# A change to a kernel

A Trainium2 kernel in Tile for eight cores. Each change is traced through the code before it is run; then its result is given, and at the end why.

## The inputs

From the reference program:

~~~python
kernel_name = 'mk_sandwich_d1_jaxref_r8_185eba'
~~~

The reference program's inputs, by name, type and shape, before any split over the cores:

~~~text
L0_attn_x: bfloat16 [8, 512, 128]
L0_attn_ln1_w: bfloat16 [128]
L0_attn_Wq: bfloat16 [128, 128]
L0_attn_Wk: bfloat16 [128, 128]
L0_attn_Wv: bfloat16 [128, 128]
L0_attn_rel_bias: bfloat16 [32, 16]
L0_attn_scale: bfloat16 [16]
L0_attn_Wo: bfloat16 [128, 128]
L0_attn_ln2_w: bfloat16 [128]
L0_attn_W1: bfloat16 [128, 512]
L0_attn_W2: bfloat16 [512, 128]
L0_ffn_router_w: bfloat16 [8, 128]
L0_ffn_gate_w: bfloat16 [8, 352, 128]
L0_ffn_up_w: bfloat16 [8, 352, 128]
L0_ffn_down_w: bfloat16 [8, 128, 352]
~~~

## The kernel

This version passes the check below.

~~~python
import math
from contextlib import ExitStack
import ml_dtypes
import numpy as np
from concourse import bass, mybir
from concourse.libnrt import (
    PhysicalAddress,
    get_dma_mask_from_physical,
    logical_to_physical_core_id,
)
BF = mybir.dt.bfloat16
F32 = mybir.dt.float32
AF = mybir.ActivationFunctionType
ALU = mybir.AluOpType
AX = mybir.AxisListType
ET = mybir.EngineType
CORES = ("core_a", "core_b", "hbm")
NSYNC = mybir.DependencyInfo(mybir.DependencyClass.NoSync, mybir.DependencyReason.DATA)
def input_shard_spec():
    return {
        "L0_attn_x": (CORES, None, None),
        "L0_ffn_gate_w": (CORES, None, None),
        "L0_ffn_up_w": (CORES, None, None),
        "L0_ffn_down_w": (CORES, None, None),
    }
def _bucket(d):
    if d < 16:
        return d
    return min(16 + int(np.float32(np.log(np.float32(d) / np.float32(16))) / np.float32(math.log(8.0)) * np.float32(16)), 31)
C_ID, C_BLK, C_SEL0, C_MASK = 0, 128, 256, 384
C_END = 388
def _consts():
    a = np.zeros((128, C_END), np.float32)
    p = np.arange(128)
    a[p, C_ID + p] = 1.0
    a[:, C_BLK:C_BLK + 128] = (p[:, None] // 8 == p[None, :] // 8)
    for c in range(4):
        a[:, C_MASK + c] = (p // 8) % 4 == c
    a[:, C_SEL0] = 1.0
    b = np.zeros((32, 256), np.float32)
    for i in range(256):
        b[_bucket(i + 1), i] += 1.0
        b[31, i] -= 1.0
    return [v.astype(ml_dtypes.bfloat16) for v in (a, b)]
def kernel(tc, ins, outs):
    nc = tc.nc
    x = ins["L0_attn_x"]
    out = outs[0]
    ca, cb = _consts()
    ca_d = nc.inline_tensor(ca, name="ca_d")
    cb_d = nc.inline_tensor(cb, name="cb_d")
    def raw(i):
        return i.ins if hasattr(i, "ins") else i
    def dep(frm, to):
        tc.add_manual_dep(raw(frm), raw(to).name, NSYNC, reason="order")
    es = ExitStack()
    with es:
        cp = es.enter_context(tc.sbuf_pool(name="cp", bufs=1))
        wk = es.enter_context(tc.sbuf_pool(name="wk", bufs=2))
        pp = es.enter_context(tc.sbuf_pool(name="pp", bufs=8))
        dr = es.enter_context(tc.tile_pool(name="dr", bufs=1, space=bass.MemoryType.DRAM))
        es2 = ExitStack()
        ps_m = es2.enter_context(tc.psum_pool(name="ps_m", bufs=3))
        ps_s = es2.enter_context(tc.psum_pool(name="ps_s", bufs=2))
        ps_y = es2.enter_context(tc.psum_pool(name="ps_y", bufs=1))
        misc = [ps_m]
        def mtile(shape, dt=F32):
            return misc[0].tile(shape, dt, name="mm", tag="m")
        mine = cp.tile([128, 1152], BF, name="mine")
        every = cp.tile([128, 8, 1152], BF, name="every")
        gb = [cp.tile([128, 8, 256], BF, name=f"gb{h}") for h in range(2)]
        tcc = es.enter_context(tc.collective(replica_groups=[list(range(8))], shared_outs=[every[:], gb[0][:], gb[1][:]], sems=3))
        nc.scalar.preload_act_table_set("natural_log_exp_and_others")
        xs = cp.tile([128, 4, 128], BF, name="xs")
        nc.sync.dma_start(out=xs[:].rearrange("p (h t) d -> p h (t d)", h=2), in_=x[0, :, :].rearrange("(h p t) d -> p h (t d)", h=2, t=2))
        sc32 = cp.tile([32, 16], BF, name="sc32")
        nc.scalar.dma_start(out=sc32[:], in_=ins["L0_attn_scale"][:].partition_broadcast(32))
        relb = cp.tile([32, 16], BF, name="relb")
        nc.scalar.dma_start(out=relb[:], in_=ins["L0_attn_rel_bias"][:, :])
        cst = cp.tile([128, C_END], BF, name="cst")
        nc.sync.dma_start(out=cst[:], in_=ca_d[:, :])
        oh = cp.tile([32, 256], BF, name="oh")
        nc.sync.dma_start(out=oh[:], in_=cb_d[:, :])
        wqkv = cp.tile([128, 3, 128], BF, name="wqkv")
        ln1 = cp.tile([128, 1], BF, name="ln1")
        sch = cp.tile([128, 1], BF, name="sch")
        nc.gpsimd.dma_start(out=ln1[:], in_=ins["L0_attn_ln1_w"][:].unsqueeze(1))
        nc.gpsimd.dma_start(out=wqkv[:, 0, :], in_=ins["L0_attn_Wq"][:, :])
        nc.gpsimd.dma_start(out=wqkv[:, 1, :], in_=ins["L0_attn_Wk"][:, :])
        nc.gpsimd.dma_start(out=sch[:], in_=ins["L0_attn_scale"][:].unsqueeze(1).broadcast_to([16, 8]))
        nc.gpsimd.dma_start(out=wqkv[:, 2, :], in_=ins["L0_attn_Wv"][:, :])
        ga = cp.tile([128, 3, 128], BF, name="ga")
        ua = cp.tile([128, 3, 128], BF, name="ua")
        da = cp.tile([128, 352], BF, name="da")
        wo = cp.tile([128, 128], BF, name="wo")
        w1 = cp.tile([128, 512], BF, name="w1")
        w2 = cp.tile([128, 4, 128], BF, name="w2")
        ln2 = cp.tile([128, 1], BF, name="ln2")
        rw = cp.tile([8, 128], BF, name="rw")
        fm = cp.tile([128, 8], F32, name="fm")
        eps6 = cp.tile([128, 1], F32, name="eps6")
        halfm = cp.tile([128, 2], F32, name="halfm")
        vx = cp.tile([128, 4, 16, 9], BF, name="vx")
        fsb = cp.tile([16, 384], BF, name="fsb")
        fdr = dr.tile([16, 384], BF, name="fdr")
        ee = cp.tile([128, 16, 384], BF, name="ee")
        rbs = cp.tile([32, 16], F32, name="rbs")
        rbh = cp.tile([32, 2, 16], BF, name="rbh")
        st = cp.tile([128, 4, 6], F32, name="st")
        mv = cp.tile([128, 4, 2], F32, name="mv")
        vv = cp.tile([128, 2, 4], F32, name="vv")
        rab = cp.tile([128, 2, 4], F32, name="rab")
        xn = cp.tile([128, 4, 128], BF, name="xn")
        xl = cp.tile([128, 4, 128], F32, name="xl")
        xlb = cp.tile([128, 4, 128], BF, name="xlb")
        xnT = cp.tile([128, 512], BF, name="xnT")
        xr = cp.tile([128, 512], BF, name="xr")
        qn = cp.tile([128, 512], BF, name="qn")
        kn = cp.tile([128, 512], BF, name="kn")
        ktm = cp.tile([128, 4, 512], BF, name="ktm")
        ident = cst[:, C_ID:C_ID + 128]
        blk1 = cst[:, C_BLK:C_BLK + 128]
        perm = lambda a: a.rearrange("b (j c) -> b c j", c=4)
        fap = fdr[:]
        def rev(kb, n):
            a = xnT[:]
            return bass.AP(a.tensor, a.offset + kb * 128 + 127, [list(a.ap[0]), [128, n], [-1, 128]])
        def bns(hf):
            for t in range(2):
                nc.vector.bn_stats(out=st[:, hf * 2 + t, :], in_=xs[:, hf * 2 + t, :])
        def stats(hf):
            bns(hf)
            stats2(hf)
        def stats2(hf):
            for t in range(2):
                nc.vector.bn_aggr(out=mv[:, hf * 2 + t, :], in_=st[:, hf * 2 + t, :])
            h2 = slice(hf * 2, hf * 2 + 2)
            nc.vector.tensor_scalar(out=vv[:, 0, h2], in0=mv[:, h2, 1], scalar1=1.0 + 1e-6, scalar2=1e-11, op0=ALU.mult, op1=ALU.add)
            nc.vector.tensor_scalar(out=vv[:, 1, h2], in0=mv[:, h2, 1], scalar1=1e-5, scalar2=None, op0=ALU.add)
            nc.scalar.activation(out=vv[:, :, h2], in_=vv[:, :, h2], func=AF.Ln)
            nc.scalar.activation(out=rab[:, :, h2], in_=vv[:, :, h2], func=AF.Exp, scale=-0.5)
        def normx(hf):
            for t in range(2):
                b = hf * 2 + t
                nc.vector.tensor_scalar(out=xn[:, b, :], in0=xs[:, b, :], scalar1=mv[:, b, 0:1], scalar2=rab[:, 0, b:b + 1], op0=ALU.subtract, op1=ALU.mult)
            xnp = mtile([128, 2, 128], BF)
            for t in range(2):
                nc.tensor.transpose(out=xnp[:, t, :], in_=xn[:, hf * 2 + t, :], identity=ident)
            return xnp
        def evacx(hf, xnp):
            hs = slice(hf * 256, hf * 256 + 256)
            nc.vector.tensor_scalar(out=xnT[:, hs].rearrange("p (q t) -> p t q", t=2), in0=xnp[:], scalar1=fm[:, 4:5], scalar2=None, op0=ALU.mult)
        def proj(hf):
            hs = slice(hf * 256, hf * 256 + 256)
            qk = ps_s.tile([128, 2, 512], F32, name="ss", tag="s")
            nc.tensor.matmul(out=qk[:, 0, 0:256], lhsT=wqkv[:, 0, :], rhs=xnT[:, hs], start=True, stop=True)
            nc.tensor.matmul(out=qk[:, 0, 256:512], lhsT=wqkv[:, 1, :], rhs=rev(hf * 2, 2), start=True, stop=True)
            sq = wk.tile([128, 512], BF, name="sq")
            nc.scalar.activation(out=sq[:], in_=qk[:, 0, :], func=AF.Square)
            nc.tensor.matmul(out=qk[:, 1, :], lhsT=blk1, rhs=sq[:], start=True, stop=True)
            rr = wk.tile([128, 512], F32, name="rr")
            nc.scalar.activation(out=rr[:], in_=qk[:, 1, :], func=AF.Ln, bias=eps6[:])
            nc.scalar.activation(out=rr[:], in_=rr[:], func=AF.Exp, scale=-0.5)
            return qk, rr
        def qkn(hf, qk, rr):
            hs = slice(hf * 256, hf * 256 + 256)
            nc.vector.tensor_tensor(out=kn[:, hs], in0=qk[:, 0, 256:512], in1=rr[:, 256:512], op=ALU.mult)
            nc.vector.scalar_tensor_tensor(out=qn[:, hs], in0=qk[:, 0, 0:256], scalar=fm[:, 6:7], in1=rr[:, 0:256], op0=ALU.mult, op1=ALU.mult)
            for c in range(4):
                nc.vector.tensor_scalar(out=ktm[:, c, hs], in0=kn[:, hs], scalar1=fm[:, c:c + 1], scalar2=None, op0=ALU.mult)
        def vproj(hf):
            hs = slice(hf * 256, hf * 256 + 256)
            nc.vector.tensor_copy(out=xr[:, hs].rearrange("p (n k) -> p n k", n=2), in_=rev(hf * 2, 2))
            v_ps = mtile([128, 2, 128])
            for t in range(2):
                nc.tensor.matmul(out=v_ps[:, t, :], lhsT=xr[:, (hf * 2 + t) * 128:(hf * 2 + t + 1) * 128], rhs=wqkv[:, 2, :], start=True, stop=True)
            return v_ps
        def vevac(hf, v_ps):
            nc.vector.tensor_copy(out=vx[:, hf * 2:hf * 2 + 2, :, 0:8], in_=v_ps[:].rearrange("p k (h d) -> p k h d", h=16))
        ms_ = es.enter_context(tc.manual_schedule(engines={ET.DVE, ET.PE, ET.Activation}))
        if True:
            nc.vector.memset(eps6[:], 1e-6)
            nc.vector.memset(halfm[:], -0.5)
            nc.vector.memset(vx[:], 1.0)
            nc.vector.memset(fsb[:, 0:128], 0.0)
            stats(0)
            nc.vector.tensor_tensor(out=rbs[:].rearrange("b (c j) -> b c j", c=4), in0=perm(relb[:]), in1=perm(sc32[:]), op=ALU.mult)
            nc.vector.tensor_copy(out=rbh[:, 0, :], in_=rbs[:])
            nc.vector.tensor_tensor(out=rbh[:, 1, :], in0=rbs[:], in1=rbh[:, 0, :], op=ALU.subtract)
            fps = mtile([16, 256])
            for i in range(2):
                nc.tensor.matmul(out=fps[:], lhsT=rbh[:, i, :], rhs=oh[:], start=i == 0, stop=i == 1)
            nc.scalar.activation(out=fsb[:, 128:384], in_=fps[:], func=AF.Exp)
            nc.sync.dma_start(out=fdr[:], in_=fsb[:])
            for c in range(4):
                src = bass.AP(fap.tensor, fap.offset + c * 4 * 384, [[1, 128], [384, 4], [1, 256]])
                nc.sync.dma_start(out=ee[:, c * 4:c * 4 + 4, 0:256], in_=src)
                nc.gpsimd.tensor_copy(out=ee[:, c * 4:c * 4 + 4, 256:384], in_=ee[:, c * 4:c * 4 + 4, 0:128])
            xnp0 = normx(0)
            nc.vector.tensor_copy(out=fm[:, 4:5], in_=ln1[:])
            bns(1)
            evacx(0, xnp0)
            stats2(1)
            qk0, rr0 = proj(0)
            nc.vector.tensor_copy(out=fm[:, 0:4], in_=cst[:, C_MASK:C_MASK + 4])
            nc.vector.tensor_copy(out=fm[:, 6:7], in_=sch[:])
            xnp1 = normx(1)
            v0 = vproj(0)
            evacx(1, xnp1)
            vevac(0, v0)
            qkn(0, qk0, rr0)
            qk1, rr1 = proj(1)
            v1 = vproj(1)
            vevac(1, v1)
        kv1 = lambda: qkn(1, qk1, rr1)
        nc.gpsimd.dma_start(out=wo[:], in_=ins["L0_attn_Wo"][:, :])
        nc.gpsimd.dma_start(out=w1[:], in_=ins["L0_attn_W1"][:, :])
        nc.gpsimd.dma_start(out=w2[:], in_=ins["L0_attn_W2"][:, :].rearrange("(c p) d -> p c d", p=128))
        nc.gpsimd.dma_start(out=ln2[:], in_=ins["L0_attn_ln2_w"][:].unsqueeze(1))
        for t, n in ((ga, "gate_w"), (ua, "up_w")):
            w = ins["L0_ffn_" + n]
            nc.gpsimd.dma_start(out=t[:, 0:2, :], in_=w[0, 0:256, :].rearrange("(c p) h -> p c h", p=128))
            nc.gpsimd.dma_start(out=t[0:96, 2, :], in_=w[0, 256:352, :])
        nc.gpsimd.dma_start(out=da[:], in_=ins["L0_ffn_down_w"][0, :, :])
        nc.gpsimd.dma_start(out=rw[:], in_=ins["L0_ffn_router_w"][:, :])
        for t in range(4):
            nc.gpsimd.tensor_scalar(out=xl[:, t, :], in0=xs[:, t, :], scalar1=mv[:, t, 0:1], scalar2=rab[:, 1, t:t + 1], op0=ALU.subtract, op1=ALU.mult)
        nc.gpsimd.tensor_copy(out=xlb[:], in_=xl[:])
        nc.gpsimd.memset(mine[:, 1024:1152], 0.0)
        nc.gpsimd.memset(mine[:, 352:384], 0.0)
        nc.gpsimd.memset(mine[:, 736:768], 0.0)
        x1 = cp.tile([128, 4, 128], F32, name="x1")
        rT = cp.tile([128, 8], BF, name="rT")
        last_exp = []
        def weights():
            for i, t in ((0, ga), (1, ua)):
                wp = mtile([128, 384], BF)
                for c in range(3):
                    n = 128 if c < 2 else 96
                    nc.tensor.transpose(out=wp[:, c * 128:c * 128 + n], in_=t[0:n, c, :], identity=ident[0:n, 0:n])
                nc.vector.tensor_copy(out=mine[:, i * 384:i * 384 + 352], in_=wp[:, 0:352])
                yield
            wp = mtile([128, 384], BF)
            for c in range(3):
                n = 128 if c < 2 else 96
                nc.tensor.transpose(out=wp[0:n, c * 128:c * 128 + 128], in_=da[:, c * 128:c * 128 + n], identity=ident)
            nc.vector.tensor_copy(out=mine[:, 768:1024], in_=wp[:, 0:256])
            nc.vector.tensor_copy(out=mine[0:96, 1024:1152], in_=wp[0:96, 256:384])
            inc = tcc.remote_dma_broadcast_einops(every[:], mine[:], remote_sem=tcc.sems[0], repeat="R p f -> S p R f")
            tcc.wait_inc(tcc.sems[0], inc, acquire=[every[:]])
            yield
            nc.vector.tensor_copy(out=fm[:, 5:6], in_=ln2[:])
            rtp = mtile([128, 8], BF)
            nc.tensor.transpose(out=rtp[:], in_=rw[:], identity=ident[0:8, 0:8])
            nc.vector.tensor_copy(out=rT[:], in_=rtp[:])
            yield
        def ln_stats(srcs, tag):
            n = len(srcs)
            s6 = wk.tile([128, 2, 6], F32, name="s6" + tag)
            m2 = wk.tile([128, 2, 2], F32, name="m2" + tag)
            ve = wk.tile([128, 2], F32, name="ve" + tag)
            rs = wk.tile([128, 2], F32, name="rs" + tag)
            for t in range(n):
                nc.vector.bn_stats(out=s6[:, t, :], in_=srcs[t])
            for t in range(n):
                nc.vector.bn_aggr(out=m2[:, t, :], in_=s6[:, t, :])
            nc.vector.tensor_scalar(out=ve[:, 0:n], in0=m2[:, 0:n, 1], scalar1=1e-5, scalar2=None, op0=ALU.add)
            nc.gpsimd.tensor_tensor(out=rs[:, 0:n], in0=ve[:, 0:n], in1=halfm[:, 0:n], op=ALU.pow)
            return m2, rs
        R0 = (384, [(0, 0, 256, 0), (1, 128, 128, 256)])
        R1 = (512, [(0, 0, 256, 0), (1, 0, 256, 256)])
        R2 = (384, [(2, 0, 256, 0), (3, 128, 128, 256)])
        tiles = [(hf, w, parts, c, jp) for hf, (w, parts) in ((0, R0), (1, R1), (1, R2)) for c in range(4) for jp in range(2)]
        pts = {}
        sps = {}
        yps = {}
        first = {}
        def S(n):
            hf, w, parts, c, jp = tiles[n]
            sp = ps_s.tile([128, 2, 512], F32, name="ss", tag="s")
            sps[n] = sp
            q0 = hf * 256
            for (kb, qo, m, col) in parts:
                for jj in range(2):
                    j = jp * 2 + jj
                    nc.tensor.matmul(out=sp[:, jj, col:col + m], lhsT=ktm[32 * j:32 * j + 32, c, kb * 128:(kb + 1) * 128],
                                     rhs=qn[32 * j:32 * j + 32, q0 + qo:q0 + qo + m], start=True, stop=True, tile_position=(32 * j, 0))
        def EX(n):
            w = tiles[n][1]
            pt = pp.tile([128, 2, 512], BF, name="pt", tag="pt")
            pts[n] = pt
            last_exp[:] = [nc.scalar.activation(out=pt[:, :, :w], in_=sps[n][:, :, :w], func=AF.Exp)]
        def EM(n):
            hf, w, parts, c, jp = tiles[n]
            pt = pts[n]
            ei = c * 4 + jp * 2
            if w == 384:
                nc.vector.tensor_tensor(out=pt[:, :, 0:384], in0=pt[:, :, 0:384], in1=ee[:, ei:ei + 2, :], op=ALU.mult)
            else:
                nc.vector.tensor_tensor(out=pt[:, :, 256:384], in0=pt[:, :, 256:384], in1=ee[:, ei:ei + 2, 128:256], op=ALU.mult)
        def acc_mm(hf, o, l, r):
            mm = nc.tensor.matmul(out=o, lhsT=l, rhs=r, start=hf not in first, stop=False, skip_group_check=True)
            if hf not in first:
                first[hf] = mm
            else:
                dep(mm, first[hf])
        def PV(n):
            hf, w, parts, c, jp = tiles[n]
            if hf not in yps:
                yps[hf] = ps_y.tile([128, 2, 16, 9], F32, name="yp", tag="yp")
            for (kb, qo, m, col) in parts:
                for b in range(m // 128):
                    for jj in range(2):
                        h = 4 * (jp * 2 + jj) + c
                        acc_mm(hf, yps[hf][:, qo // 128 + b, h, :], pts[n][:, jj, col + b * 128:col + (b + 1) * 128], vx[:, kb, h, :])
            if n == 7:
                for kb in range(4):
                    acc_mm(0, yps[0][:, 0, :, :].rearrange("p h d -> p (h d)"), cst[:, C_SEL0:C_SEL0 + 128], vx[:, kb, :, :].rearrange("p h d -> p (h d)"))
        xhTs, lgs, mxs, dgs = {}, {}, {}, {}
        def post(hf):
            yp = yps[hf]
            b2 = slice(hf * 2, hf * 2 + 2)
            rd = wk.tile([128, 2, 16], F32, name="rd")
            nc.vector.reciprocal(out=rd[:], in_=yp[:, :, :, 8])
            yy = wk.tile([128, 2, 16, 8], BF, name="yy")
            nc.vector.tensor_tensor(out=yy[:], in0=yp[:, :, :, 0:8], in1=rd[:].unsqueeze(3).broadcast_to([128, 2, 16, 8]), op=ALU.mult)
            yield
            yt_ps = mtile([128, 256], BF)
            for t in range(2):
                nc.tensor.transpose(out=yt_ps[:, t * 128:(t + 1) * 128], in_=yy[:, t, :, :].rearrange("p h d -> p (h d)"), identity=ident)
            yT = wk.tile([128, 256], BF, name="yT")
            nc.vector.tensor_copy(out=yT[:], in_=yt_ps[:])
            yield
            y2t_ps = mtile([128, 256])
            for t in range(2):
                nc.tensor.matmul(out=y2t_ps[:, t:256:2], lhsT=xlb[:, hf * 2 + t, :], rhs=ident, start=t == 0, stop=False, skip_group_check=True)
            nc.tensor.matmul(out=y2t_ps[:], lhsT=wo[:], rhs=yT[:], start=False, stop=True, skip_group_check=True)
            y2T = wk.tile([128, 256], BF, name="y2T")
            nc.scalar.activation(out=y2T[:], in_=y2t_ps[:], func=AF.Copy, scale=fm[:, 5:6])
            o_ps = mtile([128, 2, 128])
            for t in range(2):
                nc.tensor.matmul(out=o_ps[:, t, :], lhsT=yT[:, t:256:2], rhs=wo[:], start=True, stop=True)
            yield
            hT = wk.tile([128, 4, 256], BF, name="hT")
            y2 = wk.tile([128, 2, 128], F32, name="y2")
            ssq = wk.tile([128, 2], F32, name="ssq")
            junk = wk.tile([128, 2, 128], F32, name="junk")
            r2 = wk.tile([128, 2], F32, name="r2")
            nc.vector.tensor_tensor(out=y2[:], in0=o_ps[:], in1=xl[:, b2, :], op=ALU.add)
            for t in range(2):
                nc.vector.scalar_tensor_tensor(out=junk[:, t, :], in0=y2[:, t, :], scalar=1.0 / 128, in1=y2[:, t, :], op0=ALU.mult, op1=ALU.mult, accum_out=ssq[:, t:t + 1])
            for g in range(2):
                h_ps = mtile([128, 2, 256])
                for i in range(2):
                    ch = g * 2 + i
                    nc.tensor.matmul(out=h_ps[:, i, :], lhsT=w1[:, ch * 128:(ch + 1) * 128], rhs=y2T[:], start=True, stop=True)
                if g == 1:
                    nc.scalar.activation(out=hT[:, g * 2:g * 2 + 2, :], in_=h_ps[:], func=AF.Relu)
                else:
                    nc.vector.tensor_scalar(out=hT[:, g * 2:g * 2 + 2, :], in0=h_ps[:], scalar1=0.0, scalar2=None, op0=ALU.max)
                yield
            nc.vector.tensor_scalar(out=ssq[:], in0=ssq[:], scalar1=1e-6, scalar2=None, op0=ALU.add)
            nc.gpsimd.tensor_tensor(out=r2[:], in0=ssq[:], in1=halfm[:], op=ALU.pow)
            aa = wk.tile([128, 2, 128], F32, name="aa")
            xm = wk.tile([128, 2, 128], F32, name="xm")
            xhl = wk.tile([128, 2, 2, 128], BF, name="xhl")
            lg = wk.tile([128, 2, 8], F32, name="lg")
            mx = wk.tile([128, 2, 8], F32, name="mx")
            xhT = wk.tile([128, 2, 2, 128], BF, name="xhT")
            xhTs[hf], lgs[hf], mxs[hf] = xhT, lg, mx
            z_ps = mtile([128, 2, 128])
            for t in range(2):
                for ch in range(4):
                    nc.tensor.matmul(out=z_ps[:, t, :], lhsT=hT[:, ch, t:256:2], rhs=w2[:, ch, :], start=ch == 0, stop=ch == 3)
            yield
            for t in range(2):
                nc.vector.scalar_tensor_tensor(out=aa[:, t, :], in0=z_ps[:, t, :], scalar=r2[:, t:t + 1], in1=y2[:, t, :], op0=ALU.mult, op1=ALU.add)
            m2, rs = ln_stats([aa[:, t, :] for t in range(2)], "a")
            yield
            for t in range(2):
                nc.vector.tensor_scalar(out=aa[:, t, :], in0=aa[:, t, :], scalar1=m2[:, t, 0:1], scalar2=None, op0=ALU.subtract)
            for t in range(2):
                nc.vector.scalar_tensor_tensor(out=x1[:, hf * 2 + t, :], in0=aa[:, t, :], scalar=rs[:, t:t + 1], in1=xs[:, hf * 2 + t, :], op0=ALU.mult, op1=ALU.add)
            m2, rs = ln_stats([x1[:, hf * 2 + t, :] for t in range(2)], "b")
            yield
            for t in range(2):
                nc.vector.tensor_scalar(out=xm[:, t, :], in0=x1[:, hf * 2 + t, :], scalar1=m2[:, t, 0:1], scalar2=None, op0=ALU.subtract)
            for t in range(2):
                nc.vector.tensor_scalar(out=xhl[:, t, 0, :], in0=xm[:, t, :], scalar1=rs[:, t:t + 1], scalar2=None, op0=ALU.mult)
            xht_ps = mtile([128, 2, 2, 128], BF)
            for t in range(2):
                nc.vector.scalar_tensor_tensor(out=xhl[:, t, 1, :], in0=xm[:, t, :], scalar=rs[:, t:t + 1], in1=xhl[:, t, 0, :], op0=ALU.mult, op1=ALU.subtract)
            for i in range(2):
                for t in range(2):
                    nc.tensor.transpose(out=xht_ps[:, i, t, :], in_=xhl[:, t, i, :], identity=ident)
            nc.vector.tensor_copy(out=xhT[:], in_=xht_ps[:])
            yield
            l_ps = mtile([128, 2, 8])
            for t in range(2):
                for i in range(2):
                    nc.tensor.matmul(out=l_ps[:, t, :], lhsT=xhT[:, i, t, :], rhs=rT[:], start=i == 0, stop=i == 1)
            nc.vector.tensor_copy(out=lg[:], in_=l_ps[:])
            for t in range(2):
                nc.vector.max(out=mx[:, t, :], in_=lg[:, t, :])
            dl = wk.tile([128, 2, 8], F32, name="dl")
            nc.vector.tensor_tensor(out=dl[:], in0=lg[:], in1=mx[:, :, 0:1].broadcast_to([128, 2, 8]), op=ALU.subtract)
            yield
            ex = wk.tile([128, 2, 8], F32, name="ex")
            th = wk.tile([128, 2, 8], F32, name="th")
            nc.scalar.activation(out=th[:], in_=dl[:], func=AF.Tanh, scale=0.5)
            dn = wk.tile([128, 2, 8], F32, name="dn")
            nc.vector.tensor_scalar(out=dn[:], in0=th[:], scalar1=-1.0, scalar2=1.0, op0=ALU.mult, op1=ALU.add)
            nc.vector.reciprocal(out=dn[:], in_=dn[:])
            nc.vector.scalar_tensor_tensor(out=ex[:], in0=th[:], scalar=1.0, in1=dn[:], op0=ALU.add, op1=ALU.mult)
            sm = wk.tile([128, 2], F32, name="sm")
            nc.vector.tensor_reduce(out=sm[:], in_=ex[:], axis=AX.X, op=ALU.add)
            mk = wk.tile([128, 2, 8], F32, name="mk")
            for t in range(2):
                nc.vector.scalar_tensor_tensor(out=mk[:, t, :], in0=lg[:, t, :], scalar=mx[:, t, 1:2], in1=ex[:, t, :], op0=ALU.is_ge, op1=ALU.mult)
            rsm = wk.tile([128, 2], F32, name="rsm")
            nc.vector.reciprocal(out=rsm[:], in_=sm[:])
            wts = wk.tile([128, 2, 8], BF, name="wts")
            nc.vector.tensor_tensor(out=wts[:], in0=mk[:], in1=rsm[:].unsqueeze(2).broadcast_to([128, 2, 8]), op=ALU.mult)
            dg = wk.tile([128, 2, 8, 128], BF, name="dg")
            dgs[hf] = dg
            for t in range(2):
                nc.gpsimd.affine_select(out=dg[:, t, :, :], in_=wts[:, t, :].unsqueeze(2).broadcast_to([128, 8, 128]), pattern=[[0, 8], [-1, 128]],
                                        compare_op=ALU.is_equal, fill=0.0, base=0, channel_multiplier=1)
            yield
        obs = [cp.tile([128, 2, 128], BF, name=f"ob{h}") for h in range(2)]
        def moe(hf):
            xr_ = xhTs[hf][:, 0, :, :].rearrange("p t k -> p (t k)")
            ob = obs[hf]
            acc = ps_a.tile([128, 2, 128], F32, name="acc")
            hhs = {}
            mos = {}
            mss = {}
            fst = {}
            def gu(p):
                g = ps_g.tile([128, 2, 256], F32, name="g")
                u = ps_u.tile([128, 2, 256], F32, name="u")
                ch = [((2 * p + i) // 3, (2 * p + i) % 3) for i in range(2)]
                for i, (e, c) in enumerate(ch):
                    nc.tensor.matmul(out=g[:, i, :], lhsT=every[:, e, c * 128:(c + 1) * 128], rhs=xr_, start=True, stop=True)
                for i, (e, c) in enumerate(ch):
                    nc.tensor.matmul(out=u[:, i, :], lhsT=every[:, e, 384 + c * 128:384 + (c + 1) * 128], rhs=xr_, start=True, stop=True)
                sg = wk.tile([128, 2, 256], BF, name="sg", bufs=4)
                nc.scalar.activation(out=sg[:], in_=g[:], func=AF.Silu)
                hh = wk.tile([128, 2, 256], BF, name="hh", bufs=5)
                hhs[p] = hh
                if p % 4 == 2:
                    ub = wk.tile([128, 2, 256], BF, name="ub", bufs=2)
                    nc.scalar.activation(out=ub[:], in_=u[:], func=AF.Copy)
                    nc.gpsimd.tensor_tensor(out=hh[:], in0=ub[:], in1=sg[:], op=ALU.mult)
                else:
                    nc.vector.tensor_tensor(out=hh[:], in0=u[:], in1=sg[:], op=ALU.mult)
            def mo(e, c):
                n = 128 if c < 2 else 96
                if c == 0:
                    mos[e] = ps_o.tile([128, 2, 128], F32, name="mo")
                q = e * 3 + c
                for t in range(2):
                    mm = nc.tensor.matmul(out=mos[e][:, t, :], lhsT=hhs[q // 2][0:n, q % 2, t * 128:(t + 1) * 128], rhs=every[0:n, e, 768 + c * 128:768 + (c + 1) * 128],
                                          start=(c == 0 and t == 0), stop=(c == 2), skip_group_check=True)
                    if c == 0 and t == 0:
                        fst[e] = mm
                    elif c == 0:
                        dep(mm, fst[e])
            def ms(e):
                m = wk.tile([128, 2, 128], BF, name="ms", bufs=8)
                mss[e] = m
                nc.scalar.activation(out=m[:], in_=mos[e][:], func=AF.Copy)
            def accu(e):
                for t in range(2):
                    mm = nc.tensor.matmul(out=acc[:, t, :], lhsT=dgs[hf][:, t, e, :], rhs=mss[e][:, t, :], start="a" not in fst, stop=(e == 7), skip_group_check=True)
                    if "a" not in fst:
                        fst["a"] = mm
                    elif e == 0:
                        dep(mm, fst["a"])
            for p in range(14):
                if p < 12:
                    gu(p)
                m = p - 2
                if m >= 0:
                    r, e0 = m % 3, 2 * (m // 3)
                    if r == 0:
                        mo(e0, 0)
                        mo(e0, 1)
                    elif r == 1:
                        mo(e0, 2)
                        ms(e0)
                    else:
                        mo(e0 + 1, 0)
                        mo(e0 + 1, 1)
                        mo(e0 + 1, 2)
                        ms(e0 + 1)
                        accu(e0)
                    if r == 0 and e0 > 0:
                        accu(e0 - 1)
                yield
            accu(7)
            yield
            un = wk.tile([128, 2, 128], F32, name="un")
            m2, rs = ln_stats([acc[:, t, :] for t in range(2)], "c")
            for t in range(2):
                nc.vector.tensor_scalar(out=un[:, t, :], in0=acc[:, t, :], scalar1=m2[:, t, 0:1], scalar2=None, op0=ALU.subtract)
            for t in range(2):
                nc.vector.scalar_tensor_tensor(out=ob[:, t, :], in0=un[:, t, :], scalar=rs[:, t:t + 1], in1=x1[:, hf * 2 + t, :], op0=ALU.mult, op1=ALU.add)
            send(hf, ob)
            yield
        def send(hf, ob):
            obf = ob[:].rearrange("p t d -> p (t d)")
            for arm in tc.SwitchCoreId([ET.Pool, ET.SP], n=512):
                rank = arm.logical % 8
                me = int(arm) % 128
                if rank == 0:
                    tot = 0
                    for r in range(1, 8):
                        s = logical_to_physical_core_id(arm.logical + r, arm.node_id_4, trn_type="TRN2")
                        tot += bin(get_dma_mask_from_physical(s, me)).count("1")
                    nc.sync.dma_start(out=out[0, hf * 256:(hf + 1) * 256, :].rearrange("(p t) d -> p (t d)", t=2), in_=obf)
                    tcc.wait_inc(tcc.sems[1 + hf], tot, acquire=[gb[hf][:]])
                    nc.sync.dma_start(out=out[1:8, hf * 256:(hf + 1) * 256, :].rearrange("r (p t) d -> p r (t d)", t=2), in_=gb[hf][:, 1:8, :])
                else:
                    dst = logical_to_physical_core_id(arm.logical - rank, arm.node_id_4, trn_type="TRN2")
                    pa = PhysicalAddress.from_phys(dst)
                    tcc.remote_dma(gb[hf][:, rank, :], obf, remote_sem=tcc.sems[1 + hf], pid=pa.pnc, routing_id=pa.rid,
                                   dma_engine_mask=get_dma_mask_from_physical(me, dst))
        def adv(g, n=1):
            for _ in range(n):
                next(g, None)
        W = weights()
        P0 = None
        for k in range(24):
            S(k)
            EX(k)
            if k >= 1:
                EM(k - 1)
            if k == 8:
                PV(5)
                PV(6)
            elif k == 9:
                PV(7)
            elif k == 10:
                pass
            elif k >= 3:
                PV(k - 3)
            if k == 2:
                kv1()
            if 5 <= k <= 8:
                adv(W)
            if k == 9:
                P0 = post(0)
            if k >= 10 and k <= 18:
                adv(P0)
            if k == 19:
                adv(P0)
        EM(23)
        for n in (21, 22, 23):
            PV(n)
        es2.close()
        def pool(n, b):
            return es.enter_context(tc.psum_pool(name=n, bufs=b, reuse_waits="tile"))
        misc[0] = pool("ps_m2", 2)
        ps_o = pool("ps_o", 1)
        ps_a = pool("ps_a", 1)
        ps_g = pool("ps_g", 2)
        ps_u = pool("ps_u", 2)
        P1 = post(1)
        adv(P1)
        adv(P0)
        M0 = moe(0)
        for m in range(14):
            adv(M0)
            adv(P1)
        M1 = moe(1)
        adv(M1)
        adv(M0)
        adv(M1)
        adv(M0)
        for m in range(20):
            adv(M1)
~~~

## The check

Each version is built for the chip and then run in the instruction-level simulator with its race detector on. The run must end, and the outputs must be finite and agree with the reference within bounds. A version can fail by a data race, a semaphore race, a deadlock, NaN or inf, wrong values, a read of memory that it has not written, or a refusal by the build. The simulator fills memory that was never written with NaN and refuses most reads of bytes that still belong to an earlier tile. Tile gives a tile its slot at its first write; tiles of one tag take their slots in the order in which the code first writes them, while other ready work may be reordered; a deadlock over slots is found when the kernel is built. The race detector takes semaphore waits and drains, with what follows from them, as order. Queue order serves between TensorE's matmuls and transposes, except in the row-tile case below; on another engine it does not order a compute instruction's write after an earlier compute instruction's read, whatever the distance. It also counts as data races, when nothing orders them, two engines on one PSUM bank and 32-partition quadrant, reads included; two matmuls from different row tiles of one tiling mode into one bank and quadrant; and two Pool instructions in which different Q7 cores both read or both write the same 16 partitions, the cores being counted from each operand's start partition. A wait on an engine's compute instruction covers its earlier compute instructions. Most reads of SBUF or PSUM bytes last written under another tensor's name are refused, padding included.

## Change 1, to the kernel above

~~~diff
--- before.py
+++ after.py
@@ -103,7 +103,8 @@
         vx = cp.tile([128, 4, 16, 9], BF, name="vx")
         fsb = cp.tile([16, 384], BF, name="fsb")
         fdr = dr.tile([16, 384], BF, name="fdr")
-        ee = cp.tile([128, 16, 384], BF, name="ee")
+        ee = cp.tile([128, 16, 256], BF, name="ee")
+        qm = cp.tile([128, 2, 4, 256], BF, name="qm")
         rbs = cp.tile([32, 16], F32, name="rbs")
         rbh = cp.tile([32, 2, 16], BF, name="rbh")
         st = cp.tile([128, 4, 6], F32, name="st")
@@ -152,22 +153,46 @@
             nc.vector.tensor_scalar(out=xnT[:, hs].rearrange("p (q t) -> p t q", t=2), in0=xnp[:], scalar1=fm[:, 4:5], scalar2=None, op0=ALU.mult)
         def proj(hf):
             hs = slice(hf * 256, hf * 256 + 256)
-            qk = ps_s.tile([128, 2, 512], F32, name="ss", tag="s")
-            nc.tensor.matmul(out=qk[:, 0, 0:256], lhsT=wqkv[:, 0, :], rhs=xnT[:, hs], start=True, stop=True)
-            nc.tensor.matmul(out=qk[:, 0, 256:512], lhsT=wqkv[:, 1, :], rhs=rev(hf * 2, 2), start=True, stop=True)
+            qk = mtile([128, 512])
+            nc.tensor.matmul(out=qk[:, 0:256], lhsT=wqkv[:, 0, :], rhs=xnT[:, hs], start=True, stop=True)
+            nc.tensor.matmul(out=qk[:, 256:512], lhsT=wqkv[:, 1, :], rhs=rev(hf * 2, 2), start=True, stop=True)
             sq = wk.tile([128, 512], BF, name="sq")
-            nc.scalar.activation(out=sq[:], in_=qk[:, 0, :], func=AF.Square)
-            nc.tensor.matmul(out=qk[:, 1, :], lhsT=blk1, rhs=sq[:], start=True, stop=True)
+            nc.scalar.activation(out=sq[:], in_=qk[:], func=AF.Square)
+            sm_ = ps_y.tile([128, 512], F32, name="qs", tag="yp")
+            nc.tensor.matmul(out=sm_[:], lhsT=blk1, rhs=sq[:], start=True, stop=True)
             rr = wk.tile([128, 512], F32, name="rr")
-            nc.scalar.activation(out=rr[:], in_=qk[:, 1, :], func=AF.Ln, bias=eps6[:])
+            nc.scalar.activation(out=rr[:], in_=sm_[:], func=AF.Ln, bias=eps6[:])
             nc.scalar.activation(out=rr[:], in_=rr[:], func=AF.Exp, scale=-0.5)
             return qk, rr
-        def qkn(hf, qk, rr):
+        def qkn(hf, qk, rr, part=0):
             hs = slice(hf * 256, hf * 256 + 256)
-            nc.vector.tensor_tensor(out=kn[:, hs], in0=qk[:, 0, 256:512], in1=rr[:, 256:512], op=ALU.mult)
-            nc.vector.scalar_tensor_tensor(out=qn[:, hs], in0=qk[:, 0, 0:256], scalar=fm[:, 6:7], in1=rr[:, 0:256], op0=ALU.mult, op1=ALU.mult)
-            for c in range(4):
+            def ktmask(c):
                 nc.vector.tensor_scalar(out=ktm[:, c, hs], in0=kn[:, hs], scalar1=fm[:, c:c + 1], scalar2=None, op0=ALU.mult)
+            def knorm():
+                nc.vector.tensor_tensor(out=kn[:, hs], in0=qk[:, 256:512], in1=rr[:, 256:512], op=ALU.mult)
+            def qnorm():
+                nc.vector.scalar_tensor_tensor(out=qn[:, hs], in0=qk[:, 0:256], scalar=fm[:, 6:7], in1=rr[:, 0:256], op0=ALU.mult, op1=ALU.mult)
+                for j in range(4):
+                    p4 = slice(32 * j, 32 * j + 32)
+                    if hf == 0 and j >= 2:
+                        nc.scalar.activation(out=qm[p4, hf, j, :], in_=qn[p4, hs], func=AF.Copy)
+                    else:
+                        nc.vector.tensor_copy(out=qm[p4, hf, j, :], in_=qn[p4, hs])
+            if hf == 0:
+                qnorm()
+                knorm()
+                for c in range(4):
+                    ktmask(c)
+            else:
+                qnorm()
+                yield
+                knorm()
+                yield
+                for c in range(4):
+                    ktmask(c)
+                    if c % 2:
+                        yield
+            yield
         def vproj(hf):
             hs = slice(hf * 256, hf * 256 + 256)
             nc.vector.tensor_copy(out=xr[:, hs].rearrange("p (n k) -> p n k", n=2), in_=rev(hf * 2, 2))
@@ -183,6 +208,7 @@
             nc.vector.memset(halfm[:], -0.5)
             nc.vector.memset(vx[:], 1.0)
             nc.vector.memset(fsb[:, 0:128], 0.0)
+            nc.vector.memset(qm[:], 0.0)
             stats(0)
             nc.vector.tensor_tensor(out=rbs[:].rearrange("b (c j) -> b c j", c=4), in0=perm(relb[:]), in1=perm(sc32[:]), op=ALU.mult)
             nc.vector.tensor_copy(out=rbh[:, 0, :], in_=rbs[:])
@@ -194,8 +220,7 @@
             nc.sync.dma_start(out=fdr[:], in_=fsb[:])
             for c in range(4):
                 src = bass.AP(fap.tensor, fap.offset + c * 4 * 384, [[1, 128], [384, 4], [1, 256]])
-                nc.sync.dma_start(out=ee[:, c * 4:c * 4 + 4, 0:256], in_=src)
-                nc.gpsimd.tensor_copy(out=ee[:, c * 4:c * 4 + 4, 256:384], in_=ee[:, c * 4:c * 4 + 4, 0:128])
+                nc.sync.dma_start(out=ee[:, c * 4:c * 4 + 4, :], in_=src)
             xnp0 = normx(0)
             nc.vector.tensor_copy(out=fm[:, 4:5], in_=ln1[:])
             bns(1)
@@ -208,11 +233,11 @@
             v0 = vproj(0)
             evacx(1, xnp1)
             vevac(0, v0)
-            qkn(0, qk0, rr0)
+            list(qkn(0, qk0, rr0))
             qk1, rr1 = proj(1)
             v1 = vproj(1)
             vevac(1, v1)
-        kv1 = lambda: qkn(1, qk1, rr1)
+        kv1 = qkn(1, qk1, rr1)
         nc.gpsimd.dma_start(out=wo[:], in_=ins["L0_attn_Wo"][:, :])
         nc.gpsimd.dma_start(out=w1[:], in_=ins["L0_attn_W1"][:, :])
         nc.gpsimd.dma_start(out=w2[:], in_=ins["L0_attn_W2"][:, :].rearrange("(c p) d -> p c d", p=128))
@@ -267,37 +292,40 @@
             nc.vector.tensor_scalar(out=ve[:, 0:n], in0=m2[:, 0:n, 1], scalar1=1e-5, scalar2=None, op0=ALU.add)
             nc.gpsimd.tensor_tensor(out=rs[:, 0:n], in0=ve[:, 0:n], in1=halfm[:, 0:n], op=ALU.pow)
             return m2, rs
-        R0 = (384, [(0, 0, 256, 0), (1, 128, 128, 256)])
-        R1 = (512, [(0, 0, 256, 0), (1, 0, 256, 256)])
-        R2 = (384, [(2, 0, 256, 0), (3, 128, 128, 256)])
-        tiles = [(hf, w, parts, c, jp) for hf, (w, parts) in ((0, R0), (1, R1), (1, R2)) for c in range(4) for jp in range(2)]
+        units = []
+        for hf in range(2):
+            if hf:
+                for kb in range(2):
+                    units += [(hf, kb, c) for c in range(4)]
+            for c in (0, 2):
+                units += [(hf, 2 * hf, c), (hf, 2 * hf, c + 1), (hf, 2 * hf + 1, c)]
         pts = {}
         sps = {}
         yps = {}
         first = {}
         def S(n):
-            hf, w, parts, c, jp = tiles[n]
+            hf, kb, c = units[n]
             sp = ps_s.tile([128, 2, 512], F32, name="ss", tag="s")
             sps[n] = sp
-            q0 = hf * 256
-            for (kb, qo, m, col) in parts:
-                for jj in range(2):
-                    j = jp * 2 + jj
-                    nc.tensor.matmul(out=sp[:, jj, col:col + m], lhsT=ktm[32 * j:32 * j + 32, c, kb * 128:(kb + 1) * 128],
-                                     rhs=qn[32 * j:32 * j + 32, q0 + qo:q0 + qo + m], start=True, stop=True, tile_position=(32 * j, 0))
+            for i in range(2):
+                if kb == 2 * hf + 1:
+                    nc.tensor.matmul(out=sp[:, i, :], lhsT=ktm[:, c + i, kb * 128:(kb + 1) * 128], rhs=qm[:, hf, :, 128:256], start=True, stop=True)
+                else:
+                    nc.tensor.matmul(out=sp[:, i, :], lhsT=ktm[:, c, kb * 128:(kb + 1) * 128], rhs=qm[:, hf, 2 * i:2 * i + 2, :], start=True, stop=True)
         def EX(n):
-            w = tiles[n][1]
-            pt = pp.tile([128, 2, 512], BF, name="pt", tag="pt")
+            pt = pp.tile([128, 1024], BF, name="pt", tag="pt")
             pts[n] = pt
-            last_exp[:] = [nc.scalar.activation(out=pt[:, :, :w], in_=sps[n][:, :, :w], func=AF.Exp)]
+            last_exp[:] = [nc.scalar.activation(out=pt[:], in_=sps[n][:].rearrange("p a b -> p (a b)"), func=AF.Exp)]
         def EM(n):
-            hf, w, parts, c, jp = tiles[n]
+            hf, kb, c = units[n]
             pt = pts[n]
-            ei = c * 4 + jp * 2
-            if w == 384:
-                nc.vector.tensor_tensor(out=pt[:, :, 0:384], in0=pt[:, :, 0:384], in1=ee[:, ei:ei + 2, :], op=ALU.mult)
-            else:
-                nc.vector.tensor_tensor(out=pt[:, :, 256:384], in0=pt[:, :, 256:384], in1=ee[:, ei:ei + 2, 128:256], op=ALU.mult)
+            if kb == 2 * hf + 1:
+                nc.vector.tensor_tensor(out=pt[:].rearrange("p (h q) -> p h q", h=8), in0=pt[:].rearrange("p (h q) -> p h q", h=8), in1=ee[:, c * 4:c * 4 + 8, 0:128], op=ALU.mult)
+            elif kb == 2 * hf:
+                nc.vector.tensor_tensor(out=pt[:].rearrange("p (h q) -> p h q", h=4), in0=pt[:].rearrange("p (h q) -> p h q", h=4), in1=ee[:, c * 4:c * 4 + 4, :], op=ALU.mult)
+            elif kb == 1:
+                p3 = pt[:].rearrange("p (h q) -> p h q", h=4)[:, :, 0:128]
+                nc.vector.tensor_tensor(out=p3, in0=p3, in1=ee[:, c * 4:c * 4 + 4, 128:256], op=ALU.mult)
         def acc_mm(hf, o, l, r):
             mm = nc.tensor.matmul(out=o, lhsT=l, rhs=r, start=hf not in first, stop=False, skip_group_check=True)
             if hf not in first:
@@ -305,15 +333,16 @@
             else:
                 dep(mm, first[hf])
         def PV(n):
-            hf, w, parts, c, jp = tiles[n]
+            hf, kb, c = units[n]
             if hf not in yps:
                 yps[hf] = ps_y.tile([128, 2, 16, 9], F32, name="yp", tag="yp")
-            for (kb, qo, m, col) in parts:
-                for b in range(m // 128):
-                    for jj in range(2):
-                        h = 4 * (jp * 2 + jj) + c
-                        acc_mm(hf, yps[hf][:, qo // 128 + b, h, :], pts[n][:, jj, col + b * 128:col + (b + 1) * 128], vx[:, kb, h, :])
-            if n == 7:
+            for i in range(8):
+                if kb == 2 * hf + 1:
+                    b, h = 1, 4 * (i % 4) + c + i // 4
+                else:
+                    b, h = i % 2, 4 * (i // 2) + c
+                acc_mm(hf, yps[hf][:, b, h, :], pts[n][:, i * 128:(i + 1) * 128], vx[:, kb, h, :])
+            if n == 5:
                 for kb in range(4):
                     acc_mm(0, yps[0][:, 0, :, :].rearrange("p h d -> p (h d)"), cst[:, C_SEL0:C_SEL0 + 128], vx[:, kb, :, :].rearrange("p h d -> p (h d)"))
         xhTs, lgs, mxs, dgs = {}, {}, {}, {}
@@ -531,32 +560,34 @@
                 next(g, None)
         W = weights()
         P0 = None
-        for k in range(24):
+        for k in range(20):
             S(k)
             EX(k)
+            if k == 2:
+                adv(kv1)
             if k >= 1:
                 EM(k - 1)
-            if k == 8:
+            if k == 6:
+                PV(3)
+                PV(4)
+            elif k == 7:
                 PV(5)
+            elif k == 8:
                 PV(6)
-            elif k == 9:
-                PV(7)
-            elif k == 10:
-                pass
+            elif k >= 9:
+                PV(k - 2)
             elif k >= 3:
                 PV(k - 3)
-            if k == 2:
-                kv1()
+            if k in (4, 6, 7, 8):
+                adv(kv1)
             if 5 <= k <= 8:
                 adv(W)
-            if k == 9:
+            if k == 8:
                 P0 = post(0)
-            if k >= 10 and k <= 18:
+            if k >= 8:
                 adv(P0)
-            if k == 19:
-                adv(P0)
-        EM(23)
-        for n in (21, 22, 23):
+        EM(19)
+        for n in (18, 19):
             PV(n)
         es2.close()
         def pool(n, b):
~~~

### Trace

1. The diff, hunk by hunk.
- `ee` shrinks from `[128,16,384]` to `[128,16,256]`; `qm [128,2,4,256]` BF is new. Per partition that is 4096 bytes less and 4096 bytes more.
- `proj`: `qk` moves from tag "s" to tag "m" (one bank); the sum of squares moves to `sm_`, in `ps_y` tag "yp".
- `qkn` becomes a generator that also fills `qm`, partly on ScalarE.
- `nc.vector.memset(qm[:], 0.0)` is added; the `ee` load loses its Pool copy.
- `list(qkn(0, ...))` runs half 0 at once; `kv1` becomes a generator object.
- `tiles` becomes `units`; S, EX, EM and PV are rewritten; the SEL0 term moves to n == 5.
- The main loop goes from 24 to 20 trips, with new places for PV, `kv1` and `P0`.

2. Units. For hf=0, c=0 and 2 each give (0,0,c), (0,0,c+1), (0,1,c), so n=0..5. For hf=1, kb=0 and 1 give four each, n=6..13, then six diagonal units, n=14..19. That is 20, matching `range(20)`. n == 5 is the last unit of half 0, so the SEL0 term is placed correctly.

3. Does the masked contraction select the right head? `ktm[:, c]` keeps partitions with (p//8)%4 == c; `qm[:, hf, j]` is nonzero only on 32j..32j+31. The overlap is 32j+8c..+7, which is head 4j+c. The rhs is 2×256 or 4×128 = 512 columns, one bank per `sp[:, i, :]`. Every matmul spans all 128 rows, so the row tiles are gone. Closed.

4. Layout of `pt`. A normal unit has column j*256+q; chunk i gives j=i//2 and b=i%2, and PV uses h=4*(i//2)+c. A second-diagonal unit has column cc*512+j*128; PV uses h=4*(i%4)+c+i//4, b=1. Both agree. `ee` is ordered c*4+j through `perm`; the slice `c*4:c*4+8` with c=2 ends at 16. The DMA fills `ee[p,h,i]` from `fdr[h,p+i]`, with 382 the largest index, below 384. The old columns 256:384 were a copy of 0:128, which the second diagonal now reads directly. For hf=1, kb=1 the first 128 queries of each head take `ee` 128:256, as before. Closed.

5. Who writes `qm` before its reads? The memset covers all of it; half 0 is written in `list(qkn(0,...))`, half 1 by `adv(kv1)` at k=2. The first half-1 S is k=6. `ktm` for kb=2,3 is written at k=6 and k=7 (knorm at k=4); its first reader is S(14). The fifth `adv(kv1)`, at k=8, reaches only the last `yield`. Slices at 32j start at 0, 32, 64, 96 with the same partitions in and out. Closed.

6. Tag "m", three slots: fps, xnp0, qk0, xnp1, v0, qk1, v1, then the weight tiles. xnp1 follows fps's read; v0 follows `evacx(0)`; before qk1 come `evacx(1)`, `vevac(0)` and `qkn(0)`. qk1 is last read by knorm at k=4, before the first weight tile at k=5. No stall. PSUM is 3 + 2×2 + 1 = 8 banks, exactly full.

7. Tag "yp", one slot: `ps_y = ...bufs=1`. First writes in order: `sm_` of proj(0), `sm_` of proj(1), `yps[0]`, `yps[1]`. Each `sm_` is read by its `AF.Ln` before the next first write. `yps[0]` is first written by PV(0) at k=3, after proj(1)'s Ln. Closed up to there.

8. When may `yps[1]` take the slot? The reads of `yps[0]` are in `post(0)`'s first step: `nc.vector.reciprocal(out=rd[:], in_=yp[:, :, :, 8])` and the following `tensor_tensor`. The old loop ran that step at k=10 (k == 10 did `pass` for PV) and wrote `yps[1]` first with PV(8) at k=11. In the new loop k=6 does PV(3), PV(4); k=7 does PV(5); k=8 does `PV(6)`. Unit 6 is (1,0,0), so PV(6) creates and first writes `yps[1]`. In the same trip `P0 = post(0)` and `adv(P0)` stand after PV(6). The first write of the new tile is therefore coded ahead of the last reads of the tile that holds its only slot.

9. Can VectorE still reach the reciprocal while TensorE waits at PV(6)? The engines are under `tc.manual_schedule(engines={ET.DVE, ET.PE, ET.Activation})`, entered on `es` and thus open through the loop; its name and use indicate that these three queues keep code order. VectorE work at k=8: EM(7) adds nothing, since unit 7 is (1,0,1) and no branch of EM takes kb=0 with hf=1. `adv(kv1)` adds nothing. `adv(W)` runs for k=5..8: gate, up, down with broadcast, then at k=8 the fourth step:
`nc.vector.tensor_copy(out=fm[:, 5:6], in_=ln2[:])`, `nc.tensor.transpose(out=rtp[:], ...)`, `nc.vector.tensor_copy(out=rT[:], in_=rtp[:])`.
The transpose is behind PV(6) on TensorE. The `rT` copy waits for that transpose and is ahead of the reciprocal on VectorE.

10. The cycle: PV(6) waits for the release of `yps[0]`; that release waits for the reciprocal and multiply; these stand behind the `rT` copy; the copy waits for the `rtp` transpose; the transpose stands behind PV(6). With code order on TensorE and VectorE it cannot be broken. It would open if the builder let the transpose pass PV(6); how the manual schedule treats that is not in the printed lines, and the `dep(mm, first[hf])` calls leave a little doubt.

11. Remaining places. `adv(P0)` runs at k=8..19, twelve times, and `post` has eleven yields, so Tanh for half 0 falls among the Exps. The Trainium skill's ScalarE page lists tanh in the exp set and makes a set switch a matter of time, not of value. The later `adv(P0)` uses `next(g, None)`, which is harmless. `PV(k-2)` from k=9 gives 7..17, then 18 and 19, so every unit is consumed.

12. Weighing: head mapping, masks, initialisation and bank count all close. The one fault is the reuse of the single "yp" slot at k=8, a circular wait on every run if the manual order holds, and met while the build allocates slots. The forecast is a deadlock over slots.

Verdict before the run: it deadlocks (chance of passing: 9 in 100).

### Result

The version deadlocked.

~~~text
concourse.bass_interp.DeadlockException: Deadlock detected!
Tile yp_414 (needed by I-415, InstMatmult from kernel.py::330) is waiting for a slot of tag 'yp' (without tag= or offset=, a tile's tag is its name) of pool 'ps_y' (bufs=1); all of that tag's slots are held by yp_310.
If the tiles on a line above must be live at the same time, raise bufs= for their tag or give some of them another tag.
Core 0, ins I-416, InstMatmult from kernel.py::330 deadlocked waiting for instruction I-415, InstMatmult from kernel.py::330 to start in instruction I-416
Core 0, ins I-417, InstMatmult from kernel.py::330 deadlocked waiting for instruction I-415, InstMatmult from kernel.py::330 to start in instruction I-417
Core 0, ins I-419, InstMatmult from kernel.py::330 deadlocked waiting for instruction I-417, InstMatmult from kernels/tile_own_6
~~~

## Trying a fix

Steps 8 to 10 found this fault. Tile `yp_414`, wanted by I-415, is `yps[1]` in PV(6); `yp_310`, holding the only slot (`bufs=1`), is `yps[0]`. A repair must code the first step of `post(0)` after PV(5) and ahead of PV(6). The message is cut after I-419.

~~~diff
--- before.py
+++ after.py
@@ -574,4 +574,6 @@
                 PV(5)
             elif k == 8:
+                P0 = post(0)
+                adv(P0)
                 PV(6)
             elif k >= 9:
@@ -583,7 +585,5 @@
             if 5 <= k <= 8:
                 adv(W)
-            if k == 8:
-                P0 = post(0)
-            if k >= 8:
+            if k >= 9:
                 adv(P0)
         EM(19)
~~~

The reciprocal and multiply now precede both PV(6) and the `rtp` step, and need only PV(5) with its SEL0 term, coded at k=7. The slot is then released without help from later TensorE work. `post(0)` is still advanced 12 times, and its next step stays at k=9, so tag "m" keeps its order. What remains is a value or race fault in the new units that the deadlock hid; the head mapping and masks close by reading, so a pass is likely. Chance of passing: 86 in 100.

The patched version passed the check.

The run confirms that the order of `post(0)`'s first step and PV(6) was the fault and that nothing hidden behind it fails the check; the patched version was not run on a chip. The patch cures it and keeps all of the change. PV(6) had to wait for those reads anyway; the router copy into `rT` now queues behind them on VectorE. The "must" before the run was too strict: by the cycle of step 10, the reads coded after PV(6) but ahead of `adv(W)` would not depend on TensorE work behind PV(6) either. The patch moves them ahead of both, so its run does not tell the two orders apart. A second "yp" slot has no room: step 6 counts eight banks, exactly full.

## Why change 1 failed

Tile gives a tile its slot at its first write, so on a tag with one slot the last reads of the old tile must be reachable without anything queued behind that write. The rule comes from the check's text; the order comes from the code. Before change 1, `pass` at k == 10 let `post(0)` read `yps[0]` there, and PV(8) wrote `yps[1]` first at k == 11.

On a chip. The build stops while the instructions are being ordered, so no program exists and nothing reaches a chip.

The trace in hindsight. Steps 8 and 10 decided the case, and their ordering argument holds. Step 9 found the edge through the `rT` copy; recounting `weights()` gives gate, up, down and router at k = 5, 6, 7 and 8, as stated. Steps 9 and 10 rested on a guess that the manual schedule keeps code order, since the builder's handling is not printed. The result settles the doubt in step 10: TensorE did not get past PV(6). The printed message does not show the VectorE side of the cycle. The patched version supports the closings on head layout, `qm` initialisation and the eight PSUM banks, as it keeps those lines.

To carry over. When a software-pipelined loop is renumbered, find the trip that first writes each new tile of a `bufs=1` tag, and check that the last reads of the previous tile can run without anything queued behind that write. Coding them before it is the simple way; where they are coded after it, look for work ahead of them on the reader's engine that waits for something behind the write.
